# Transformer layer with blended causal attention and 2-of-4 sparse gated feed-forward

A Trainium2 kernel in raw Bass, and a series of changes to it. Each change is traced through the code, then its result is given.

The kernel projects 1024 tokens to queries and keys, stacks base and feature rows for eight head pairs into three buffers `k_st[b]` and `q_st[b]`, and runs causal attention with a row maximum in 12 steps per pair. PE does the matmuls and transposes into eight PSUM banks, ACT does exponentials and high halves, DVE does low halves, statistics and comparisons, Pool does masks, fills and blends, and SP does most of the loads. The feed-forward loop `F_ORDER` then forms gate and up products, keeps two of each four by magnitude in `hid`, and accumulates eight `down` matmuls per tile of 128 tokens. Late buffers such as `yt_hi`, `sg`, `hid0` and `at_hi` reuse the SBUF of closed attention buffers. Explicit semaphores order the engines, with counts worked out in Python from the use lists.

## The inputs

The reference program's inputs, by name, type and shape:

~~~text
L0_attn_hidden_states: float32 [1, 1024, 256]
L0_attn_Wq: float32 [256, 256]
L0_attn_Wk: float32 [256, 256]
L0_attn_Wv: float32 [256, 256]
L0_attn_Wo: float32 [256, 256]
L0_attn_splat_positions: float32 [16, 8, 16]
L0_attn_splat_directions: float32 [16, 8, 16]
L0_attn_splat_log_scales: float32 [16, 8]
L0_attn_splat_log_amplitudes: float32 [16, 8]
L0_attn_directional_strength: float32 []
L0_attn_position_sensitivity: float32 []
L0_attn_gsa_strength: float32 []
L0_ffn_w_gate: float32 [256, 1024]
L0_ffn_w_up: float32 [256, 1024]
L0_ffn_w_down: float32 [1024, 256]
~~~

## The kernel

This version passes the check below. Parts that the changes do not touch are left out, as marked.

~~~python
from contextlib import ExitStack
import concourse.bass as bass
from concourse import mybir
F32 = mybir.dt.float32
F32R = mybir.dt.float32r
BF16 = mybir.dt.bfloat16
ALU = mybir.AluOpType
ACT = mybir.ActivationFunctionType
AX = mybir.AxisListType.X
P = 128
BANK = 512
EPS = 1e-5
MASKED = -1e30
def build_kernel(nc, X, WQ, WK, WV, WO, POS, DIR, LSC, LAM, DST, PSE, GSA, WG, WU, WD, OUT):
    _, S, D = X.shape
    H, NS, HD = POS.shape
    I = WG.shape[1]
    T = S // P
    KC = D // P
    PAIRS = H // KC
    HPC = H // KC
    G = S // BANK
    TPG = BANK // P
    SPL = 2 * NS
    assert KC == 2 and SPL == HD and HPC * HD == P and G == 2
    BASE, FEAT = 0, 67
    M_ROW, D_ROW = 65, FEAT + 3 * SPL
    ZERO = 3 * HD
    PLAIN, GUIDED = M_ROW, D_ROW
    NB = 3
    NP = 4
    PV_LAG = 2
    PPC = PAIRS // KC
    SETS = I // (4 * P)
    HC = I // P
    SCALE = float(HD) ** -0.5
    steps = [(p, g, kt) for p in range(PAIRS) for g in range(G) for kt in range(TPG * (g + 1))]
    SPP = len(steps) // PAIRS
    def q_offset(g, kt):
        return max(0, kt - TPG * g) * P
    HALF = BANK // 2
    def score_parts(g, kt):
        d = q_offset(g, kt)
        w = BANK - d
        return [(hh, v, d, w) for hh in range(2) for v in ([(0, 1)] if w <= HALF else [(0,), (1,)])]
# ... lines 46 to 48 left out
    def row_pieces(i):
        n = (i + 1) * P
        return [(0, n, n)] if n <= BANK else [(0, n - BANK, n - BANK), (n - BANK, BANK, BANK)]
    PIECES = max(len(row_pieces(i)) for i in range(T))
    def row_items(p):
        return [("max", p, hh, i, c, v, nv) for hh in range(KC) for i in range(T)
                for c, piece in enumerate(row_pieces(i))
                for v, nv in (((0, 2),) if max(piece[1], HALF) <= HALF else ((0, 1), (1, 1)))]
# ... lines 57 to 60 left out
    NR = 4
    NSC = 7 - NR
    LEAD = 10
    TURN_LAG = 4
    A_FIRST = ([("xt", 0), ("xt", 1), ("wt", 0), ("xt", 2), ("xt", 3), ("wt", 1)]
               + [("proj", 0, w, hf) for w in range(2) for hf in range(2)] + [("bt", 0), ("bt", 1)]
               + [(k, 0, w, hf) for w in range(2) for hf in range(2) for k in ("gauss", "dirp")])
    A_LATER = ([("wt", 2), ("wt", 3)] + [("v", b) for b in range(4)]
               + [use for w in range(2) for use in [("proj", 1, w, 0), ("proj", 1, w, 1)]
                  + [(k, 1, w, hf) for hf in range(2) for k in ("gauss", "dirp")]])
    A_USES = A_FIRST + A_LATER
    A_BANK = [n % 8 for n in range(len(A_FIRST))] + [NR + n % NR for n in range(len(A_LATER))]
    A_READ = {"xt": "ad", "wt": "ad", "bt": "d", "proj": "ad", "gauss": "a", "dirp": "a", "v": "a"}
# ... lines 74 to 123 left out
    def latest(banks, end, bank):
        return max([n + 1 for n in range(end) if banks[n] == bank], default=0)
    with ExitStack() as ctx:
        def sem(name):
            return ctx.enter_context(nc.semaphore(name))
        def sb(name, shape, dt, own=ctx, **kw):
            return own.enter_context(nc.sbuf_tensor(name, shape, dt, **kw))
        ps = ctx.enter_context(nc.psum_tensor("ps", [P, 8, BANK], F32))
# ... lines 132 to 144 left out
        rw = sb("rw", [P, 16], F32)
        otmp = sb("otmp", [P, TPG, KC, 2, HD], F32)
        sc = sb("sc", [P, 8], F32)
        blend = sb("blend", [P, 8, 2], F32)
# ... lines 149 to 159 left out
        first = ExitStack()
        k_st = [sb("k_st0", [P, KC, S], F32R, first)]
        q_st = [sb("q_st0", [P, KC, S], F32R, first)]
        right = ExitStack()
        base_hi = [sb(f"base_hi{n}", [P, KC, S], F32R, right, side="right") for n in "qk"]
# ... lines 165 to 171 left out
        right.close()
        wg_hi = sb("wg_hi", [P, KC, SETS, 4, P], F32R, side="right")
        wg_lo = sb("wg_lo", [P, KC, SETS, 4, P], F32R, side="right")
        wu_hi = sb("wu_hi", [P, KC, SETS, 4, P], F32R, side="right")
        wu_lo = sb("wu_lo", [P, KC, SETS, 4, P], F32R, side="right")
        wd = sb("wd", [P, HC, D], F32, side="right")
        unsplit = ExitStack()
# ... lines 179 to 182 left out
        def temporaries(c):
            for name, tiles in (("lin", lin), ("sq", sq), ("gauss", gauss), ("dirp", dirp)):
                tile = sb(f"{name}{c}", [P, 2 - c, S], F32, early)
                tiles[c] = [tile[:, min(w, 1 - c)] for w in range(2)]
        temporaries(0)
        w_hi = sb("w_hi", [P, 3, KC, D], F32R, early)
        w_lo = sb("w_lo", [P, 3, KC, D], F32R, early)
        xt_hi = sb("xt_hi", [P, KC, S], F32R, early)
        xt_lo = sb("xt_lo", [P, KC, S], F32R, early)
        temporaries(1)
        xs = attn[:].rearrange("p t d -> p (t d)")[:, 0:KC * 3 * P].rearrange(
            "p (c j h d) -> p c j h d", c=KC, j=3, h=HPC)
        bt = sb("bt", [P, KC, 3, P], F32, early)
        early.close()
        mid = ExitStack()
        for n in range(1, NB):
            k_st.append(sb(f"k_st{n}", [P, KC, S], F32R, mid))
            q_st.append(sb(f"q_st{n}", [P, KC, S], F32R, mid))
        pr = sb("pr", [P, NP, 4, BANK], F32, mid)
        mid.close()
        first.close()
        y = attn
        yt_hi = sb("yt_hi", [P, KC, S], F32R)
        yt_lo = sb("yt_lo", [P, KC, S], F32R)
        sg = sb("sg", [P, 4, BANK], F32)
        hid = [sb("hid0", [P, 4, BANK], F32)]
        at_hi = sb("at_hi", [P, KC, BANK], F32R)
        at_lo = sb("at_lo", [P, KC, BANK], F32R)
        hid += [sb(f"hid{n}", [P, 4, BANK], F32) for n in range(1, 3)]
        hid.append(vx[:, 4:8].rearrange("p t h e -> p t (h e)"))
        mag = vx[:, 0:4].rearrange("p t h e -> p t (h e)")
        beats = sb("beats", [P, 6, BANK], BF16)
        sums = sb("sums", [P, 4, BANK], BF16)
        wins = sb("wins", [P, 4, BANK], BF16)
        x_loaded = [sem(f"x_loaded{n}") for n in range(2)]
        w_loaded, spl_loaded = [sem(f"w_loaded{n}") for n in range(4)], sem("spl_loaded")
        consts = sem("consts")
        spl_act, spl_dve = sem("spl_act"), sem("spl_dve")
        spread, by_row = sem("spread"), sem("by_row")
        a_pe, a_act, a_dve = sem("a_pe"), sem("a_act"), sem("a_dve")
        lin_read = sem("lin_read")
        feat_f, feat_h, feat_l = sem("feat_f"), sem("feat_h"), sem("feat_l")
        attn_done = sem("attn_done")
        reused = [sem(f"reused{b}") for b in range(NB)]
        st_loaded = [[sem(f"st_loaded{b}{hh}") for hh in range(2)] for b in range(NB)]
        m_loaded = sem("m_loaded")
        ring_full, ring_free = sem("ring_full"), sem("ring_free")
        rows_ready = sem("rows_ready")
        s_full, exp_done = sem("s_full"), sem("exp_done")
        masked = sem("masked")
        pv_done, o_evac = sem("pv_done"), sem("o_evac")
        chain = sem("chain")
        raw_loaded = [sem(f"raw_loaded{n}") for n in range(3)]
        prep = sem("prep")
        half_hi = sem("half_hi")
        f_pe, f_act, f_dve = sem("f_pe"), sem("f_act"), sem("f_dve")
        var_ready, std_ready, y_ready = sem("var_ready"), sem("std_ready"), sem("y_ready")
        mag_ready, compared = sem("mag_ready"), sem("compared")
        summed = sem("summed")
        sparse_ready = sem("sparse_ready")
        out_ready, stored = sem("out_ready"), sem("stored")
        def units(first, end):
            return [(k, m // (4 * SETS), m // 4 % SETS, m % 4) for m in range(first, end) for k in ("gate", "up")]
        F_ORDER = ([("turned",)] + units(0, 1) + [("at", 2), ("at", 3)] + units(1, 2) + [("wo", 2), ("wo", 3)]
                   + units(2, 3) + [("normed",)] + units(3, 4) + [("yt", 2), ("yt", 3)] + units(4, 8 * SETS)
                   + [("down", t) for t in range(T)])
        F_USES = [u for u in F_ORDER if u[0] not in ("turned", "normed")]
        LAST_TILES = [slice(0, TPG), slice(TPG, T)]
        F_READ = {"at": "ad", "wo": "d", "yt": "ad", "gate": "a", "up": "d", "down": "d"}
        def counted(uses, read, who):
            out = [0]
            for u in uses:
                out.append(out[-1] + (who in read[u[0]]))
            return out
        def loads(b, count):
            return 16 * (12 * count + max(count - 1, 0))
        A_ACT, A_DVE = counted(A_USES, A_READ, "a"), counted(A_USES, A_READ, "d")
        F_ACT, F_DVE = counted(F_USES, F_READ, "a"), counted(F_USES, F_READ, "d")
        a_index = {u: n for n, u in enumerate(A_USES)}
        f_index = {u: n for n, u in enumerate(F_USES)}
        def hidden_count(m):
            return F_DVE[f_index[("up", m // (4 * SETS), m // 4 % SETS, m % 4)] + 1]
        def bank_free(pe, uses, read, acts, dves, act_sem, dve_sem, n, prior):
            if prior >= 0:
                if "a" in read[uses[prior][0]]:
                    pe.wait_ge(act_sem, acts[prior + 1])
                if "d" in read[uses[prior][0]]:
                    pe.wait_ge(dve_sem, dves[prior + 1])
        block = ctx.enter_context(nc.Block())
        @block.sync
        def _(sp):
            xv = X[0].rearrange("(t p) d -> p t d", p=P)
            for n, w in enumerate((WQ, WK, WV, WO)):
                if n < 2:
                    sp.dma_start(x_sb[:, 4 * n:4 * n + 4, :], xv[:, 4 * n:4 * n + 4, :]).then_inc(x_loaded[n], 16)
                sp.dma_start(w_nat[:, n], w.rearrange("(c p) d -> p c d", p=P)).then_inc(w_loaded[n], 16)
            def stack(p, hh, part):
                b, h = p % NB, 2 * p + hh
                c, r = h // HPC, HD * (h % HPC)
                for dst, src, row in {"bq": ((q_st, base_hi[0], BASE), (q_st, base_hi[0], BASE + HD), (q_st, base_lo[0], BASE + 2 * HD)),
                                      "bk": ((k_st, base_hi[1], BASE), (k_st, base_lo[1], BASE + HD), (k_st, base_hi[1], BASE + 2 * HD)),
                                      "fq": ((q_st, feat_hi[0], FEAT), (q_st, feat_hi[0], FEAT + HD), (q_st, feat_lo[0], FEAT + 2 * HD)),
                                      "fk": ((k_st, feat_hi[1], FEAT), (k_st, feat_lo[1], FEAT + HD), (k_st, feat_hi[1], FEAT + 2 * HD))}[part]:
                    sp.dma_start(dst[b][row:row + HD, hh, :].bitcast(F32),
                                 src[r:r + HD, c, :].bitcast(F32)).then_inc(st_loaded[b][hh], 16)
            def whole(p):
                for hh in range(2):
                    for part in ("bq", "bk", "fq", "fk"):
                        stack(p, hh, part)
                    if p >= NB:
                        b = p % NB
                        sp.dma_start(q_st[b][M_ROW:M_ROW + 2, hh, :].bitcast(F32),
                                     k_st[b][ZERO:ZERO + 2, hh, :].bitcast(F32)).then_inc(st_loaded[b][hh], 16)
            sp.wait_ge(reused[0], 3)
            for w, base, feature in ((0, "bq", "fq"), (1, "bk", "fk")):
                sp.wait_ge(a_act, A_ACT[a_index[("proj", 0, w, 1)] + 1])
                sp.wait_ge(a_dve, A_DVE[a_index[("proj", 0, w, 1)] + 1])
                for hh in range(2):
                    stack(0, hh, base)
                sp.wait_ge(feat_h, 2 * (w + 1))
                sp.wait_ge(feat_l, 2 * (w + 1))
                for hh in range(2):
                    stack(0, hh, feature)
            for p in range(1, NB):
                sp.wait_ge(reused[p], 3)
                whole(p)
            for p in range(PAIRS):
                if p + 3 < PAIRS:
                    sp.wait_ge(s_full, parts_by[SPP * (p + 1)])
                    if p + 3 == PPC:
                        sp.wait_ge(feat_h, 8)
                        sp.wait_ge(feat_l, 8)
                    whole(p + 3)
                if p + 3 == PAIRS - 1:
                    for b in range(NB):
                        for hh in range(2):
                            sp.wait_ge(st_loaded[b][hh], loads(b, len(range(b, PAIRS, NB))))
                    sp.dma_start(raw[0][:], WG.rearrange("(k p) i -> p k i", p=P)).then_inc(raw_loaded[0], 16)
                    sp.dma_start(raw[1][:], WU.rearrange("(k p) i -> p k i", p=P)).then_inc(raw_loaded[1], 16)
                    sp.dma_start(wd[:].rearrange("p m n -> p (m n)"), WD.rearrange("(s j c) n -> j s c n", s=SETS, c=4)).then_inc(raw_loaded[2], 16)
            ov = OUT[0].rearrange("(t p) d -> p t d", p=P)
            for t in range(T):
                sp.wait_ge(out_ready, t + 1)
                sp.dma_start(ov[:, t, :], x_sb[:, t, :]).then_inc(stored, 16)
            sp.wait_ge(stored, 16 * T)
        @block.gpsimd
        def _(pool):
            def constant_rows(b):
                for n, (tile, rows, value) in enumerate(((q_st[b], slice(0, 128), 0.0), (k_st[b], slice(0, 64), 0.0),
                                                         (k_st[b], slice(64, 128), 1.0))):
                    pool.memset(tile[rows].bitcast(F32), value).then_inc(reused[b], 1)
                    pool.wait_ge(reused[b], n + 1)
            pool.memset(ident[:], 0.0).then_inc(consts, 1)
            pool.wait_ge(consts, 1)
            pool.affine_select(out=ident[:], in_=ident[:], compare_op=ALU.not_equal, fill=1.0, base=0,
                               pattern=[[-1, P]], channel_multiplier=1).then_inc(consts, 1)
            pool.memset(spread_rows[:], 0.0).then_inc(spread, 1)
            pool.wait_ge(spread, 1)
            for c in range(KC):
                pool.affine_select(out=spread_rows[:, c], in_=spread_rows[:, c], compare_op=ALU.not_equal, fill=1.0,
                                   base=-HPC * NS * c, pattern=[[-NS, HPC], [0, 2], [-1, NS]],
                                   channel_multiplier=1).then_inc(spread, 1)
            pool.memset(half[:], 1.0).then_inc(consts, 1)
            pool.wait_ge(consts, 3)
            pool.affine_select(out=half[:], in_=half[:], compare_op=ALU.is_ge, fill=0.0, base=-NS,
                               pattern=[[-HD, HPC]], channel_multiplier=1).then_inc(consts, 1)
            pool.wait_ge(consts, 4)
            pool.affine_select(out=half[:], in_=half[:], compare_op=ALU.is_ge, fill=0.0, base=HD - 1,
                               pattern=[[HD, HPC]], channel_multiplier=-1).then_inc(consts, 1)
            constant_rows(0)
            pool.memset(causal[:], 0.0).then_inc(consts, 1)
            pool.wait_ge(consts, 6)
            pool.affine_select(out=causal[:], in_=causal[:], compare_op=ALU.is_ge, fill=MASKED, base=BANK - P,
# ... lines 356 to 364 left out
            for n in range(8):
                c, w, hf = n // 4, n // 2 % 2, n % 2
                cols = slice(hf * BANK, hf * BANK + BANK)
                pool.wait_ge(feat_h, n + 1)
                pool.tensor_tensor(feat_lo[w][:, c, cols], gauss[c][w][:, cols], feat_hi[w][:, c, cols].bitcast(F32),
# ... lines 370 to 375 left out
            def slices():
                for n, (src, hi, lo) in enumerate(((raw[0], wg_hi, wg_lo), (raw[1], wu_hi, wu_lo))):
                    rv = src[:].rearrange("p (k s j c) -> p k s c j", k=KC, s=SETS, c=4)
                    for k in range(KC):
                        for s in range(SETS):
                            yield n, rv[:, k, s], hi[:, k, s], lo[:, k, s]
            def split(m, n, src, hi, lo):
                pool.wait_ge(raw_loaded[n], 16)
                pool.tensor_scalar(hi, src, 1.0, 0.0, ALU.mult, ALU.add).then_inc(prep, 1)
                pool.wait_ge(prep, 2 * m + 1)
                pool.tensor_tensor(lo, src, hi.bitcast(F32), ALU.subtract).then_inc(prep, 1)
            def mask(s):
                p, g, kt = steps[s]
                if kt < TPG * g:
                    return
                d = q_offset(g, kt)
                pool.wait_ge(exp_done, parts_by[s + 1])
                pool.affine_select(out=pr[:, s % NP, :, d:d + P], in_=pr[:, s % NP, :, d:d + P], compare_op=ALU.is_ge,
                                   fill=0.0, base=0, pattern=[[0, 4], [1, P]], channel_multiplier=-1).then_inc(masked, 1)
            def maxima(p):
                pool.wait_ge(ring_free, ring_at[("turn_max", p)] + 1)
                for row, first in ((M_ROW, 0), (D_ROW, 32)):
                    pool.dma_start(q_st[p % NB][row:row + 2, :, :].bitcast(F32),
                                   m_t[first:first + 32, p % 2, :]).then_inc(m_loaded, 16)
            def blend_sum(p, g):
                pool.wait_ge(ring_free, ring_at[("turn_out", p, g)] + 1)
                dst = attn[:, TPG * g:TPG * (g + 1), 2 * HD * p:2 * HD * (p + 1)].rearrange("p t (h e) -> p t h e", h=2)
                pool.tensor_tensor(dst, otmp[:, :, :, 0, :], otmp[:, :, :, 1, :], ALU.add).then_inc(attn_done, 1)
            work = list(enumerate(slices()))
            maxima(0)
            for s in range(len(steps)):
# ... lines 407 to 417 left out
        def magnitude(act, m):
            u, c = m // 4, m % 4
            act.wait_ge(f_dve, hidden_count(m))
            if c == 0 and u >= 1:
                act.wait_ge(compared, u)
            act.activation(mag[:, c, :], hid[u % 4][:, c, :], ACT.Abs).then_inc(mag_ready, 1)
        def deviation(act, n, tiles):
            act.wait_ge(var_ready, n)
            act.activation(rstd[:, tiles, 1:2], rstd[:, tiles, 0:1], ACT.Sqrt).then_inc(std_ready, 1)
        def high_half(act, kind, b, bank):
            dst, t = (at_hi, 2 * P * (b % 2)) if kind == "at" else (yt_hi, 2 * P * b)
            return act.activation(dst[:, :, t:t + 2 * P], ps[:, bank, :].rearrange("p (k t) -> p k t", k=KC), ACT.Copy)
        @block.scalar
        def _(act):
# ... lines 432 to 439 left out
            def scales():
                act.wait_ge(spl_loaded, 16 * 7)
                act.wait_ge(spl_dve, 1)
                act.activation(spk[:, :, 2:3], spar[:, :, 2 * HD:2 * HD + 1], ACT.Exp, scale=-2.0)
                act.activation(spk[:, :, 3:4], spar[:, :, 2 * HD + 1:2 * HD + 2], ACT.Exp)
                act.activation(sc[:, 3:4], sc[:, 2:3], ACT.Exp, scale=-1.0).then_inc(spl_act, 1)
            def norms():
                act.wait_ge(spl_dve, 2)
                act.activation(spk[:, :, 5:6], spk[:, :, 4:5], ACT.Sqrt).then_inc(spl_act, 1)
            n_feat = 0
            def feature_high(m):
                c, w, hf = m // 4, m // 2 % 2, m % 2
                cols = slice(hf * BANK, hf * BANK + BANK)
                act.wait_ge(feat_f, m + 1)
                act.activation(feat_hi[w][:, c, cols], gauss[c][w][:, cols], ACT.Copy).then_inc(feat_h, 1)
# ... lines 455 to 504 left out
            def evacuate(n):
                last = SPP * (n // G) + (TPG if n % G == 0 else SPP)
                act.wait_ge(pv_done, last)
                if n >= 2:
                    act.wait_ge(ring_full, ring_at[("turn_out", (n - 2) // G, n % G)] + 1)
                act.activation(o_sb[:, n % 2, :], ps[:, 7, :], ACT.Copy).then_inc(o_evac, 1)
# ... lines 511 to 533 left out
            for use in F_ORDER:
# ... lines 535 to 547 left out
                if kind in ("at", "yt"):
                    high_half(act, kind, use[1], bank).then_inc(f_act, 1)
                elif kind == "gate":
                    _, nn, s, c = use
                    u = nn * SETS + s
                    m = 4 * u + c
                    if m >= 4:
                        act.wait_ge(f_dve, hidden_count(m - 4))
                    act.activation(sg[:, m % 4, :], ps[:, bank, :], ACT.Silu).then_inc(f_act, 1)
                    if m > marked:
                        magnitude(act, marked)
# ... lines 559 to 564 left out
        def _(pe):
            def three(out, lhs, rhs, first, last, **kw):
                pe.matmul(out, lhs[0], rhs[0], start=first, stop=False, **kw)
                pe.matmul(out, lhs[0], rhs[1], start=False, stop=False, **kw)
                return pe.matmul(out, lhs[1], rhs[0], start=False, stop=last, **kw)
# ... lines 570 to 572 left out
            def opening_use(n):
                use = A_USES[n]
                kind, bank = use[0], A_BANK[n]
                bank_free(pe, A_USES, A_READ, A_ACT, A_DVE, a_act, a_dve, n, latest(A_BANK, n, bank) - 1)
                if n == 7:
                    pe.wait_ge(spl_dve, 1)
# ... lines 579 to 605 left out
                elif kind == "proj":
                    _, c, w, hf = use
                    cols = slice(hf * BANK, hf * BANK + BANK)
                    dims = slice(P * c, P * c + P)
                    pe.wait_ge(a_dve, A_DVE[max(a_index[("wt", w)], a_index[("xt", 2 * hf + 1)]) + 1])
                    for k in range(KC):
                        mm = three(ps[:, bank, :], (w_hi[:, w, k, dims], w_lo[:, w, k, dims]),
                                   (xt_hi[:, k, cols], xt_lo[:, k, cols]), k == 0, k == KC - 1)
                elif kind == "gauss":
                    _, c, w, hf = use
                    cols = slice(hf * BANK, hf * BANK + BANK)
                    pe.wait_ge(a_dve, A_DVE[a_index[("proj", c, w, hf)] + 1])
                    pe.wait_ge(a_dve, A_DVE[a_index[("bt", 1)] + 1])
# ... lines 619 to 624 left out
                elif kind == "v":
                    pe.wait_ge(a_dve, A_DVE[a_index[("wt", 2)] + 1])
                    for j in range(2):
                        t = 2 * use[1] + j
                        tok = slice(P * t, P * t + P)
                        for k in range(KC):
                            mm = three(ps[:, bank, j * D:(j + 1) * D], (xt_hi[:, k, tok], xt_lo[:, k, tok]),
                                       (w_hi[:, 2, k, :], w_lo[:, 2, k, :]), k == 0, k == KC - 1)
                mm.then_inc(a_pe, 1)
            for n in range(len(A_FIRST)):
                opening_use(n)
            def turn_tiles(kind, b, bank):
                src = attn if kind == "at" else y
                for k in range(KC):
                    for t in range(2):
                        o = (2 * k + t) * P
                        mm = pe.transpose(ps[:, bank, o:o + P], src[:, 2 * b + t, P * k:P * (k + 1)], ident[:])
                return mm
            def project_out(b, bank):
                for j in range(2):
                    tok = slice(P * (2 * (b % 2) + j), P * (2 * (b % 2) + j + 1))
                    for k in range(KC):
                        mm = three(ps[:, bank, j * D:(j + 1) * D], (at_hi[:, k, tok], at_lo[:, k, tok]),
                                   (wo_hi[:, k, :], wo_lo[:, k, :]), k == 0, k == KC - 1)
                return mm
            def down(t, u, bank, members=range(4)):
                tok = slice(P * (t % TPG), P * (t % TPG + 1))
                for c in members:
                    m = 4 * (u % SETS) + c
                    mm = pe.matmul(ps[:, bank, 0:D], hid[u % 4][:, c, tok], wd[:, m, :], start=(m == 0), stop=(m == HC - 1))
                return mm
            def item(it):
                if it[0] == "rows":
                    return
                if it[0] == "a":
                    opening_use(it[1])
                    return
                r = ring_at[it]
                slot = ring_bank[r]
                if latest(ring_bank, r, slot):
                    pe.wait_ge(ring_free, latest(ring_bank, r, slot))
                else:
                    prior = latest(A_BANK, len(A_FIRST), slot) - 1
                    bank_free(pe, A_USES, A_READ, A_ACT, A_DVE, a_act, a_dve, None, prior)
                if it[0] == "max":
                    _, p, hh, i, c, v0, nv = it
                    b = p % NB
                    if i == 0 and v0 == 0:
                        pe.wait_ge(st_loaded[b][hh], loads(b, p // NB + 1))
                        pe.wait_ge(reused[b], 3)
                    first, n, _ = row_pieces(i)[c]
                    n = max(n, HALF)
                    for v in range(v0, v0 + nv):
                        at = (v - v0) * n
                        rows = (PLAIN, GUIDED)[v]
                        mm = pe.matmul(ps[:, slot, at:at + n], q_st[b][0:rows, hh, i * P:(i + 1) * P],
                                       k_st[b][0:rows, hh, first:first + n], start=(v == v0), stop=True,
                                       skip_group_check=(v > v0))
                elif it[0] == "turn_max":
# ... lines 684 to 686 left out
                elif it[0] in ("at", "yt"):
                    if it[0] == "at":
                        pe.wait_ge(attn_done, G * PAIRS - 1)
                    else:
                        pe.wait_ge(y_ready, 2 * it[1] + 2)
                    mm = turn_tiles(it[0], it[1], slot)
                elif it[0] == "wo":
                    pe.wait_ge(ring_free, ring_at[("at", it[1])] + 1)
                    mm = project_out(it[1], slot)
                else:
                    _, p, g = it
                    n = G * p + g
                    pe.wait_ge(o_evac, n + 1)
                    for t in range(TPG):
                        mm = pe.transpose(ps[:, slot, t * P:(t + 1) * P], o_sb[:, n % 2, t * P:(t + 1) * P], ident[:])
                mm.then_inc(ring_full, 1)
            def values(s):
                p, g, kt = steps[s]
                off = q_offset(g, kt)
                pe.wait_ge(exp_done, parts_by[s + 1])
                if kt >= TPG * g:
                    pe.wait_ge(masked, masked_by[s + 1])
                if kt == 0 and s > 0:
                    pe.wait_ge(o_evac, G * p + g)
                for t in range(4):
                    mm = pe.matmul(ps[32 * t:32 * t + 32, 7, off:BANK], vx[:, kt, 2 * p + t // 2, :],
                                   pr[:, s % NP, t, off:BANK], start=(kt == 0), stop=(kt == TPG * (g + 1) - 1),
                                   skip_group_check=True)
                mm.then_inc(pv_done, 1)
            for it in before:
                item(it)
            def scores(s, t):
# ... lines 719 to 724 left out
                if latest(score_bank, n, bank):
                    pe.wait_ge(exp_done, latest(score_bank, n, bank))
                else:
                    pe.wait_ge(a_act, A_ACT[-1])
                    pe.wait_ge(a_dve, A_DVE[-1])
                if bank < NR:
                    pe.wait_ge(ring_free, latest(ring_bank, few, bank))
                for j, v in enumerate(vs):
                    q, rows = g * BANK + d, (PLAIN + 2, GUIDED + 2)[v]
                    mm = pe.matmul(ps[:, bank, j * width:(j + 1) * width], k_st[b][0:rows, hh, kt * P:(kt + 1) * P],
                                   q_st[b][0:rows, hh, q:q + width], start=(j == 0), stop=True,
                                   skip_group_check=(j > 0))
                mm.then_inc(s_full, 1)
# ... lines 738 to 755 left out
            for use in F_ORDER:
# ... lines 757 to 761 left out
                n += 1
                bank = (n + NR) % 8
                if bank == 7 and n < 8:
                    pe.wait_ge(o_evac, G * PAIRS)
                elif bank < NR and n < 8:
                    pe.wait_ge(ring_free, latest(ring_bank, len(ring), bank))
                bank_free(pe, F_USES, F_READ, F_ACT, F_DVE, f_act, f_dve, n, n - 8)
                if kind in ("at", "yt"):
                    if kind == "at":
                        pe.wait_ge(attn_done, G * PAIRS)
                    else:
                        pe.wait_ge(y_ready, 2 * use[1] + 2)
                    mm = turn_tiles(kind, use[1], bank)
                elif kind == "wo":
                    pe.wait_ge(f_dve, F_DVE[f_index[("at", use[1])] + 1])
                    mm = project_out(use[1], bank)
                elif kind in ("gate", "up"):
                    _, nn, s, c = use
                    cols = slice(nn * BANK, nn * BANK + BANK)
                    if nn == 1:
                        pe.wait_ge(f_dve, F_DVE[f_index[("yt", 3)] + 1])
                    hi, lo = (wg_hi, wg_lo) if kind == "gate" else (wu_hi, wu_lo)
                    for k in range(KC):
                        mm = three(ps[:, bank, :], (hi[:, k, s, c], lo[:, k, s, c]),
                                   (yt_hi[:, k, cols], yt_lo[:, k, cols]), k == 0, k == KC - 1)
                else:
                    t = use[1]
                    if t < TPG:
                        pe.wait_ge(sparse_ready, 4 * SETS)
                        for u in range(SETS):
                            mm = down(t, u, bank)
                    else:
                        if t == TPG:
                            pe.wait_ge(sparse_ready, 4 * 3)
                            for j in range(TPG):
                                if j > 0:
                                    bank_free(pe, F_USES, F_READ, F_ACT, F_DVE, f_act, f_dve, n + j, n + j - 8)
                                down(t + j, 2, (n + j + NR) % 8)
                            for c in range(3):
                                pe.wait_ge(sparse_ready, 4 * 3 + c + 1)
                                for j in range(TPG):
                                    down(t + j, 3, (n + j + NR) % 8, [c])
                            pe.wait_ge(sparse_ready, 4 * 4)
                        mm = down(t, 3, bank, [3])
                mm.then_inc(f_pe, 1)
        def compare(dve, u):
            if u >= 1:
                dve.wait_ge(sparse_ready, 4 * u)
            dve.wait_ge(mag_ready, 4 * u + 4)
            dve.tensor_tensor(beats[:, 0:3, :], mag[:, 0:1, :].broadcast_to([P, 3, BANK]), mag[:, 1:4, :], ALU.is_ge)
            dve.tensor_tensor(beats[:, 3:5, :], mag[:, 1:2, :].broadcast_to([P, 2, BANK]), mag[:, 2:4, :], ALU.is_ge)
            dve.tensor_tensor(beats[:, 5, :], mag[:, 2, :], mag[:, 3, :], ALU.is_ge).then_inc(compared, 1)
        def add_beats(dve, u):
            dve.wait_ge(compared, u + 1)
            dve.tensor_tensor(sums[:, 0:2, :], beats[:, 0:4:3, :], beats[:, 1:5:3, :], ALU.add)
            dve.tensor_tensor(sums[:, 2:4, :], beats[:, 1:3, :], beats[:, 3:5, :], ALU.add).then_inc(summed, 1)
        def add_wins(dve, u):
            dve.wait_ge(summed, 2 * u + 1)
            dve.tensor_tensor(wins[:, 0:4:3, :], sums[:, 0:4:3, :], beats[:, 2:6:3, :], ALU.add)
            dve.tensor_tensor(wins[:, 1:3, :], sums[:, 1:3, :], beats[:, 0:6:5, :], ALU.subtract).then_inc(summed, 1)
        def keep(dve, u):
            h = hid[u % 4]
            dve.wait_ge(summed, 2 * u + 2)
            for c, (limit, op) in enumerate(((2.0, ALU.is_ge), (1.0, ALU.is_ge), (0.0, ALU.is_le), (1.0, ALU.is_le))):
                dve.scalar_tensor_tensor(out=h[:, c, :], in0=wins[:, c, :], scalar=limit, in1=h[:, c, :],
                                         op0=op, op1=ALU.mult).then_inc(sparse_ready, 1)
        @block.vector
        def _(dve):
            links = [0]
            def link(ins, between=None):
                links[0] += 1
                ins.then_inc(chain, 1)
                if between is not None:
                    turned_low(between)
                dve.wait_ge(chain, links[0])
            def turned_low(n):
                kind, b = A_USES[n]
                dve.wait_ge(a_pe, n + 1)
                dve.wait_ge(a_act, A_ACT[n + 1])
                src = ps[:, A_BANK[n], :].rearrange("p (k t) -> p k t", k=KC)
                if kind == "xt":
                    hi, lo = xt_hi[:, :, 2 * P * b:2 * P * (b + 1)], xt_lo[:, :, 2 * P * b:2 * P * (b + 1)]
                else:
                    hi, lo = (w_hi[:, b], w_lo[:, b]) if b < 3 else (wo_hi[:], wo_lo[:])
                dve.tensor_tensor(lo, src, hi.bitcast(F32), ALU.subtract).then_inc(a_dve, 1)
            turned_low(0)
# ... lines 848 to 916 left out
            def low_half(kind, b, bank):
                hi, lo = (at_hi, at_lo) if kind == "at" else (yt_hi, yt_lo)
                t = 2 * P * (b % 2 if kind == "at" else b)
                return dve.tensor_tensor(lo[:, :, t:t + 2 * P], ps[:, bank, :].rearrange("p (k t) -> p k t", k=KC),
                                         hi[:, :, t:t + 2 * P].bitcast(F32), ALU.subtract)
            def residual(t, bank):
                return dve.tensor_tensor(y[:, t:t + 2, :], ps[:, bank, :].rearrange("p (t d) -> p t d", t=2),
                                         x_sb[:, t:t + 2, :], ALU.add)
            def variance(tiles, src):
                for t in tiles:
                    ins = dve.bn_stats(stats[:, t, :], src[:, t, :])
                link(ins)
                for t in tiles:
                    ins = dve.bn_aggr(mv[:, t, :], stats[:, t, :])
                link(ins)
            def add_eps(tiles):
                dve.tensor_scalar(rstd[:, tiles, 0:1], mv[:, tiles, 1:2], EPS, None, ALU.add).then_inc(var_ready, 1)
            def normalize(tiles, src, dst, count, done):
                dve.wait_ge(std_ready, count)
                link(dve.reciprocal(rstd[:, tiles, 2:3], rstd[:, tiles, 1:2]))
                for t in range(tiles.start, tiles.stop):
                    dve.tensor_scalar(dst[:, t, :], src[:, t, :], mv[:, t, 0:1], rstd[:, t, 2:3],
                                      ALU.subtract, ALU.mult).then_inc(done, 1)
            dve.wait_ge(consts, 7)
            r = 0
            for it in vector_items:
# ... lines 943 to 980 left out
                elif it[0] in ("at", "yt"):
                    dve.wait_ge(half_hi, it[1] + (1 if it[0] == "at" else 3))
                    low_half(it[0], it[1], slot).then_inc(ring_free, 1)
                elif it[0] == "wo":
# ... lines 985 to 1002 left out
            for use in F_ORDER:
# ... lines 1004 to 1013 left out
                if "a" in F_READ[kind]:
                    dve.wait_ge(f_act, F_ACT[n + 1])
                if kind in ("at", "yt"):
                    low_half(kind, use[1], bank).then_inc(f_dve, 1)
                elif kind == "wo":
                    t = 2 * use[1]
                    residual(t, bank).then_inc(f_dve, 1)
                    dve.wait_ge(f_dve, F_DVE[n + 1])
                    variance([t, t + 1], y)
                    if use[1] == 3:
                        add_eps(slice(TPG, T))
                elif kind == "up":
                    _, nn, s, c = use
                    u = nn * SETS + s
                    dve.wait_ge(f_act, F_ACT[n])
                    dve.tensor_tensor(hid[u % 4][:, c, :], ps[:, bank, :], sg[:, c, :],
                                      ALU.mult).then_inc(f_dve, 1)
                    if c < 3 and u >= 1:
                        (add_beats, add_wins, keep)[c](dve, u - 1)
# ... lines 1033 to 1038 left out
                else:
                    t = use[1]
                    dve.tensor_tensor(x_sb[:, t, :], ps[:, bank, 0:D], y[:, t, :], ALU.add).then_inc(f_dve, 1)
                    for m, tiles in enumerate(LAST_TILES):
                        if t == tiles.stop - 1:
                            dve.wait_ge(f_dve, F_DVE[n + 1])
                            variance(range(tiles.start, tiles.stop), x_sb)
                            add_eps(tiles)
# ... lines 1047 to 1049 left out
_INS = ["L0_attn_hidden_states", "L0_attn_Wq", "L0_attn_Wk", "L0_attn_Wv", "L0_attn_Wo",
# ... lines 1051 to 1053 left out
def kernel(**inputs):
# ... lines 1055 to 1060 left out
    for name in _INS:
# ... lines 1062 to 1065 left out
        args.append(nc.dram_tensor(f"in_{name}_dram", a.shape, _mybir.dt.from_np(a.dtype), kind="ExternalInput").ap())
    out = nc.dram_tensor("out_0_dram", (1, 1024, 256), _mybir.dt.float32, kind="ExternalOutput").ap()
# ... lines 1068 to 1071 left out
~~~

## The check

Each version is built for the chip and then run in the instruction-level simulator with its race detector on. The run must end, and the outputs must be finite and agree with the reference within bounds. A version can fail by a data race (a PSUM bank conflict among them), a semaphore race, a deadlock, NaN or inf, wrong values, a read of memory that it has not written, or a refusal by the build. The simulator fills memory that was never written with NaN and refuses most reads of bytes that still belong to an earlier tile.

## Change 1, to the kernel above

~~~diff
--- before.py
+++ after.py
@@ -204,11 +204,10 @@
         y = attn
         yt_hi = sb("yt_hi", [P, KC, S], F32R)
         yt_lo = sb("yt_lo", [P, KC, S], F32R)
-        sg = sb("sg", [P, 4, BANK], F32)
-        hid = [sb("hid0", [P, 4, BANK], F32)]
         at_hi = sb("at_hi", [P, KC, BANK], F32R)
         at_lo = sb("at_lo", [P, KC, BANK], F32R)
-        hid += [sb(f"hid{n}", [P, 4, BANK], F32) for n in range(1, 3)]
+        sg = sb("sg", [P, 4, BANK], F32)
+        hid = [sb(f"hid{n}", [P, 4, BANK], F32) for n in range(3)]
         hid.append(vx[:, 4:8].rearrange("p t h e -> p t (h e)"))
         mag = vx[:, 0:4].rearrange("p t h e -> p t (h e)")
         beats = sb("beats", [P, 6, BANK], BF16)
~~~

The change allocates `at_hi` and `at_lo` ahead of `sg` and `hid0`, which shifts the SBUF addresses of these buffers. Two things are to be checked: whether the last accesses to whatever earlier held the new bytes of `at_hi` and `at_lo` are ordered before `high_half` and `low_half` write them, and whether the same holds for `sg` and `hid[0]` before their first writes.

With S = 1024, `yt_hi` and `yt_lo` take 8 KiB per partition each and refill the 16 KiB of `k_st0` and `q_st0`. `at_hi` and `at_lo`, 4 KiB each, now come next and fall on the two planes of `k_st1`. Pairs use buffer `p % NB`, so buffer 1 serves pairs 1, 4 and 7, and pair 7 is the last.

Of the `at` blocks, `F_ORDER` holds only `("at", 2)` and `("at", 3)`. Blocks 0 and 1 go through `item`, which waits for `attn_done` at `G * PAIRS - 1`, or 15. That is the blend of pair 7's g = 0, and by `evacuate` it rests on `pv_done` 88 of 96. The score matmuls of steps 88 to 95, pair 7's g = 1, read `k_st[b]` with b = 1. The wait for 15 in place of 16 lets block 0's transposes run among these steps, and no count in this chain includes the scores that PE issues after them. Nothing orders ACT's `high_half` write of `at_hi` after the later reads of steps 92 to 95, so the two race.

`sg` moves onto `q_st1` and `hid[0]` onto `k_st2`, last used by pair 5. Both are first written in the `F_ORDER` loop, later than `("at", 0)`, so `at_hi` is where the fault is met.

Verdict: it fails with a data race.

Result: the version failed with a data race.

~~~text
RaceCondition: Single-core race (core 0)
WRITE(at_hi) without proper synchronization with prior op READ(k_st1) which is PE instruction #1373, but this WRITE is only synchronized with PE instructions through #1368.
Prior Instruction I-3969 :  PE Matmult wait:S[exp_done]>=304 out=[dt.float32@ps_set+2560:[[4096, 128], [1, 512]]] in=[dt.float32r@q_st1_set+512:[[2048, 67], [1, 512]], dt.float32r@k_st1_set+512:[[2048, 67], [1, 128]]] start_tensor_calc=True stop_tensor_calc=True tile_size=(128, 128) tile_position=(0, 0)  update:S[s_full]++1
Current Instruction I-1473 : ACT Activation wait:S[ring_full]>=344 out=[dt.float32r@at_hi_set:[[1024, 128], [512, 2], [1, 256]]] in=[dt.float32@ps_set+512:[[4096, 128], [1, 512]], 0, 1, 0] func=ActivationFunctionType.Copy  update:S[half_hi]++1
~~~

## Change 2, to the kernel above

~~~diff
--- before.py
+++ after.py
@@ -328,10 +328,9 @@
         @block.gpsimd
         def _(pool):
             def constant_rows(b):
-                for n, (tile, rows, value) in enumerate(((q_st[b], slice(0, 128), 0.0), (k_st[b], slice(0, 64), 0.0),
-                                                         (k_st[b], slice(64, 128), 1.0))):
+                for tile, rows, value in ((q_st[b], slice(0, 128), 0.0), (k_st[b], slice(0, 64), 0.0),
+                                          (k_st[b], slice(64, 128), 1.0)):
                     pool.memset(tile[rows].bitcast(F32), value).then_inc(reused[b], 1)
-                    pool.wait_ge(reused[b], n + 1)
             pool.memset(ident[:], 0.0).then_inc(consts, 1)
             pool.wait_ge(consts, 1)
             pool.affine_select(out=ident[:], in_=ident[:], compare_op=ALU.not_equal, fill=1.0, base=0,
@@ -647,9 +646,9 @@
                         mm = three(ps[:, bank, j * D:(j + 1) * D], (at_hi[:, k, tok], at_lo[:, k, tok]),
                                    (wo_hi[:, k, :], wo_lo[:, k, :]), k == 0, k == KC - 1)
                 return mm
-            def down(t, u, bank, members=range(4)):
+            def down(t, u, bank):
                 tok = slice(P * (t % TPG), P * (t % TPG + 1))
-                for c in members:
+                for c in range(4):
                     m = 4 * (u % SETS) + c
                     mm = pe.matmul(ps[:, bank, 0:D], hid[u % 4][:, c, tok], wd[:, m, :], start=(m == 0), stop=(m == HC - 1))
                 return mm
@@ -786,23 +785,10 @@
                                    (yt_hi[:, k, cols], yt_lo[:, k, cols]), k == 0, k == KC - 1)
                 else:
                     t = use[1]
-                    if t < TPG:
-                        pe.wait_ge(sparse_ready, 4 * SETS)
-                        for u in range(SETS):
-                            mm = down(t, u, bank)
-                    else:
-                        if t == TPG:
-                            pe.wait_ge(sparse_ready, 4 * 3)
-                            for j in range(TPG):
-                                if j > 0:
-                                    bank_free(pe, F_USES, F_READ, F_ACT, F_DVE, f_act, f_dve, n + j, n + j - 8)
-                                down(t + j, 2, (n + j + NR) % 8)
-                            for c in range(3):
-                                pe.wait_ge(sparse_ready, 4 * 3 + c + 1)
-                                for j in range(TPG):
-                                    down(t + j, 3, (n + j + NR) % 8, [c])
-                            pe.wait_ge(sparse_ready, 4 * 4)
-                        mm = down(t, 3, bank, [3])
+                    nn = t // TPG
+                    pe.wait_ge(sparse_ready, 4 * SETS * (nn + 1))
+                    for u in range(nn * SETS, (nn + 1) * SETS):
+                        mm = down(t, u, bank)
                 mm.then_inc(f_pe, 1)
         def compare(dve, u):
             if u >= 1:
~~~

The change drops the waits between the memsets of `constant_rows` and has each `down` tile wait once for its whole half before running all its matmuls. Two things are to be checked: whether every later access to `q_st[b]` and `k_st[b]` is ordered after all three increments of `reused[b]`, and whether `sparse_ready` can reach `4 * SETS * (nn + 1)` without needing a `down` result held behind that wait.

Each memset still adds one to `reused[b]`, and SP and PE wait for 3, the total, so all three have completed before any load or matmul touches the buffers. The `down` waits ask for 8 on tiles 0 to 3 and 16 on tiles 4 to 7. The kernel above already waits for `4 * 4` before tile 4's `f_pe` increment, so 16 needs no later `down` result. Both places hold.

What decides is the order among the memsets. The first covers partitions 0 to 127 of `q_st[b]`, so Q7 core 4 writes partitions 64 to 79. The third starts at partition 64 of `k_st[b]`, and cores take sixteen partitions each from an instruction's first one, so there core 0 writes 64 to 79.

The Trainium skill's GPSIMD Engine Reference states that consecutive Pool instructions are no barrier: a core goes on when its own share is done. Core 0 can finish its shares of the first two memsets and start the third while core 4 is still in the first. Two cores then write the same sixteen partitions at the same time, though in different buffers, already in `constant_rows(0)`, a hazard that the check counts as a data race.

Verdict: it fails with a data race.

Result: the version failed with a data race.

~~~text
RaceCondition: Serialization hazard (Pool instruction with Q7 core 4 writing SBUF partitions 64-79 then Pool instruction with Q7 core 0 writing SBUF partitions 64-79): the earlier instruction is Pool instruction #14 and engine Pool is only synchronized with Pool instructions through #12 when the current instruction issues; two Q7 cores both reading, or both writing, the same 16 SBUF partitions at the same time can corrupt data and hang the Pool engine (seen on trn2 hardware). Make the Pool engine wait for the earlier instruction's completion before it issues the current one.
Earlier instruction:
I-324 :  PL Memset out=[dt.float32@q_st0_set:[[2048, 128], [1, 2048]]] mode=Const constant=0  update:S[reused0]++1
Current instruction:
[cut]
~~~

## Change 3, to the kernel above

~~~diff
--- before.py
+++ after.py
@@ -786,23 +786,10 @@
                                    (yt_hi[:, k, cols], yt_lo[:, k, cols]), k == 0, k == KC - 1)
                 else:
                     t = use[1]
-                    if t < TPG:
-                        pe.wait_ge(sparse_ready, 4 * SETS)
-                        for u in range(SETS):
-                            mm = down(t, u, bank)
-                    else:
-                        if t == TPG:
-                            pe.wait_ge(sparse_ready, 4 * 3)
-                            for j in range(TPG):
-                                if j > 0:
-                                    bank_free(pe, F_USES, F_READ, F_ACT, F_DVE, f_act, f_dve, n + j, n + j - 8)
-                                down(t + j, 2, (n + j + NR) % 8)
-                            for c in range(3):
-                                pe.wait_ge(sparse_ready, 4 * 3 + c + 1)
-                                for j in range(TPG):
-                                    down(t + j, 3, (n + j + NR) % 8, [c])
-                            pe.wait_ge(sparse_ready, 4 * 4)
-                        mm = down(t, 3, bank, [3])
+                    nn = t // TPG
+                    pe.wait_ge(sparse_ready, 4 * SETS * (nn + 1))
+                    for u in range(nn * SETS, (nn + 1) * SETS):
+                        mm = down(t, u, bank)
                 mm.then_inc(f_pe, 1)
         def compare(dve, u):
             if u >= 1:
~~~

The change replaces the staged accumulation of the last four `down` tiles with one wait per tile followed by all its matmuls. Two things are to be checked: whether `sparse_ready` at `4 * SETS * (nn + 1)` covers every `hid` slice the tile reads and is reached without a later `down` result, and whether each bank is released by `bank_free` before the `start` matmul writes it.

`keep(u)` adds four to `sparse_ready`, one per chunk of `hid[u % 4]`, and `compare(u)` waits for `4 * u`, so groups finish in order. SETS is 2: tiles 0 to 3 wait for 8 and read `hid[0]` and `hid[1]`, and tiles 4 to 7 wait for 16 and read `hid[2]` and `hid[3]`. Four groups have four buffers, so none is overwritten. The removed code already waited for `4 * 4` ahead of tile 4's `f_pe` increment, so reaching 16 never needed a `down` result from tile 4 on, and the wait for 8 is unchanged. The count covers the data and is reached.

`F_USES` has 32 gate and up uses and six others before the first `down`, so tile t is use 38 + t, in banks 2 to 7, then 0 and 1. The previous users, 30 to 37, are the gates and ups of units 12 to 15. `bank_free` stands ahead of the branch and waits on `f_act` for a gate and `f_dve` for an up. Each tile then runs m = 0 to 7 in its own bank, with `start` only at m = 0, so every group accumulates whole.

Verdict: it passes the check.

Result: the version passed the check.

## Change 4, on top of change 3

This one passes the check and is taken as given; later changes start from it.

~~~diff
--- before.py
+++ after.py
@@ -247,7 +247,7 @@
                    + units(2, 3) + [("normed",)] + units(3, 4) + [("yt", 2), ("yt", 3)] + units(4, 8 * SETS)
                    + [("down", t) for t in range(T)])
         F_USES = [u for u in F_ORDER if u[0] not in ("turned", "normed")]
-        LAST_TILES = [slice(0, TPG), slice(TPG, T)]
+        LAST_TILES = [slice(0, TPG), slice(TPG, T - 2), slice(T - 2, T - 1), slice(T - 1, T)]
         F_READ = {"at": "ad", "wo": "d", "yt": "ad", "gate": "a", "up": "d", "down": "d"}
         def counted(uses, read, who):
             out = [0]
@@ -647,9 +647,9 @@
                         mm = three(ps[:, bank, j * D:(j + 1) * D], (at_hi[:, k, tok], at_lo[:, k, tok]),
                                    (wo_hi[:, k, :], wo_lo[:, k, :]), k == 0, k == KC - 1)
                 return mm
-            def down(t, u, bank, members=range(4)):
+            def down(t, u, bank):
                 tok = slice(P * (t % TPG), P * (t % TPG + 1))
-                for c in members:
+                for c in range(4):
                     m = 4 * (u % SETS) + c
                     mm = pe.matmul(ps[:, bank, 0:D], hid[u % 4][:, c, tok], wd[:, m, :], start=(m == 0), stop=(m == HC - 1))
                 return mm
~~~

## Change 5, on top of change 4

~~~diff
--- before.py
+++ after.py
@@ -247,7 +247,7 @@
                    + units(2, 3) + [("normed",)] + units(3, 4) + [("yt", 2), ("yt", 3)] + units(4, 8 * SETS)
                    + [("down", t) for t in range(T)])
         F_USES = [u for u in F_ORDER if u[0] not in ("turned", "normed")]
-        LAST_TILES = [slice(0, TPG), slice(TPG, T - 2), slice(T - 2, T - 1), slice(T - 1, T)]
+        LAST_TILES = [slice(0, TPG), slice(TPG, T)]
         F_READ = {"at": "ad", "wo": "d", "yt": "ad", "gate": "a", "up": "d", "down": "d"}
         def counted(uses, read, who):
             out = [0]
~~~

The change merges the last three entries of `LAST_TILES` into one, so the last four tiles share one round of statistics and normalisation. Two things are to be checked: whether the `chain` increment on only the last `bn_stats` and `bn_aggr` of a group covers all its tiles, and whether the `var_ready` and `std_ready` counts agree with two groups on both engines.

`variance` issues `bn_stats` for tiles 4 to 7, and `link(ins)` puts one `chain` increment on tile 7's instruction while `links[0]` grows by one, so count and wait agree. VectorE runs its queue in strict order, and the Trainium skill's page VectorE: DVE Perf Modes states that a semaphore removes the stale read after a write that was measured there. Tile 7 has the semaphore, and the wait for its increment also covers tiles 4 to 6, whose instructions come earlier in the queue. The same holds for `bn_aggr` before `add_eps`. `dve.wait_ge(f_dve, F_DVE[n + 1])` covers the four sums in `x_sb`.

`t == tiles.stop - 1` is now true at t = 3 and t = 7, so `add_eps` adds two to `var_ready`. The resulting list is letter for letter the line of the kernel above, which passes the check. The version it starts from otherwise differs from that kernel only in `down` and PE's tile branch, where neither `var_ready` nor `std_ready` occurs. Every increment and wait on the two therefore agrees on ACT and DVE, and the two groups normalise four tiles each, all eight that SP stores.

Verdict: it passes the check.

Result: the version passed the check.
